# A change to a kernel

A Trainium2 kernel in Tile for eight cores. Each change is traced through the code before it is run; then its result is given, and at the end why.

## The inputs

From the reference program:

~~~python
kernel_name = 'mk_adaln_d1_jaxref_r8_43ea11'
~~~

The reference program's inputs, by name, type and shape, before any split over the cores:

~~~text
L0_attn_x: bfloat16 [4, 512, 256]
L0_attn_wq: bfloat16 [256, 256]
L0_attn_wk: bfloat16 [256, 64]
L0_attn_wv: bfloat16 [256, 64]
L0_attn_wo: bfloat16 [256, 256]
L0_ffn_gate_w: bfloat16 [16, 256]
L0_ffn_expert_up_w: bfloat16 [16, 352, 256]
L0_ffn_expert_down_w: bfloat16 [16, 256, 176]
L0_ffn_shared_up_w: bfloat16 [704, 256]
L0_ffn_shared_down_w: bfloat16 [256, 352]
L0_c: bfloat16 [4, 256]
L0_wmod: bfloat16 [256, 1536]
~~~

## The kernel

This version passes the check below.

~~~python
import contextlib
import math
import ml_dtypes
import numpy as np
import concourse.bass as bass
from concourse import mybir
from concourse.kernels.custom_comms.operand import get_peer_info
from concourse.libnrt import PhysicalAddress, logical_to_physical_core_id
ACT = mybir.ActivationFunctionType
ALU = mybir.AluOpType
AX = mybir.AxisListType
BF = mybir.dt.bfloat16
F32 = mybir.dt.float32
REPEAT = 2
GROUPS = [list(range(8))]
def input_shard_spec():
    return {
        "L0_attn_x": (("core_a", "core_b"), None, None),
        "L0_c": (("core_a", "core_b"), None),
    }
def _tables():
    f = np.arange(64)[None, :]
    p = np.arange(128)[:, None]
    masks = np.stack([2 * f + j >= p for j in range(2)]).astype(np.float32)
    ident = np.eye(128, dtype=np.float32)
    ones8 = np.zeros((128, 4, 32), np.float32)
    for i in range(4):
        ones8[:, i, 8 * i : 8 * i + 8] = 1
    key = np.arange(256)[None, :]
    caps = np.stack([np.where(key <= 2 * p + j, 3.3e38, -3.3e38) for j in range(2)]).astype(np.float32)
    b = ml_dtypes.bfloat16
    return masks.astype(b), ident.astype(b), ones8.reshape(128, 128).astype(b), caps.astype(b)
def kernel(tc, ins, outs):
    nc = tc.nc
    out = outs[0]
    x, c = ins["L0_attn_x"], ins["L0_c"]
    wq, wk, wv, wo = (ins["L0_attn_" + n] for n in ("wq", "wk", "wv", "wo"))
    gate_w, eu, ed = ins["L0_ffn_gate_w"], ins["L0_ffn_expert_up_w"], ins["L0_ffn_expert_down_w"]
    su, sd, wmod = ins["L0_ffn_shared_up_w"], ins["L0_ffn_shared_down_w"], ins["L0_wmod"]
    np_mask, np_id, np_ones8, np_cap = _tables()
    d_mask, d_id = nc.inline_tensor(np_mask, name="t_mask"), nc.inline_tensor(np_id, name="t_id")
    d_ones8 = nc.inline_tensor(np_ones8, name="t_ones")
    d_cap = nc.inline_tensor(np_cap, name="t_cap")
    with (
        tc.sbuf_pool(name="w", bufs=1) as w,
        tc.sbuf_pool(name="st", bufs=4) as st,
        tc.sbuf_pool(name="pp", bufs=8) as pp,
        tc.tile_pool(name="dp", bufs=1, space=bass.MemoryType.DRAM) as dp,
        tc.psum_pool(name="ps", bufs=3) as ps,
        tc.psum_pool(name="pm", bufs=2) as pm,
        contextlib.ExitStack() as es,
    ):
        ET = mybir.EngineType
        es.enter_context(tc.manual_schedule(engines={ET.PE, ET.Activation, ET.DVE, ET.Pool, ET.SP}))
        def S():
            return ps.tile([128, 2, 512], F32, name="s")
        def M(dt=F32):
            return pm.tile([128, 512 if dt == F32 else 1024], dt, name="m")
        xa = w.tile([128, 4, 256], BF, name="xa")
        xv = x[0].rearrange("(k p) d -> p k d", p=128)
        cT = w.tile([128, 2], BF, name="cT")
        wm = w.tile([128, 2, 1536], BF, name="wm")
        wmv = wmod[:, :].rearrange("(k p) n -> p k n", p=128)
        ident = w.tile([128, 128], BF, name="ident")
        ones8 = w.tile([128, 4, 32], BF, name="ones8")
        wqs = w.tile([128, 2, 288], BF, name="wqs")
        nc.vector.memzero(wqs[:, :, 256:288])
        wks = w.tile([128, 2, 64], BF, name="wks")
        wkp = w.tile([128, 2, 8, 32], BF, name="wkp")
        wvs = w.tile([128, 2, 64], BF, name="wvs")
        wos = w.tile([128, 2, 256], BF, name="wos")
        wog = w.tile([128, 2, 256], BF, name="wog")
        mask = w.tile([128, 64], BF, name="mask")
        cap = w.tile([128, 256], BF, name="cap")
        xo = w.tile([128, 2, 256], BF, name="xo")
        wdT = w.tile([128, 9, 256], BF, name="wdT")
        cwB = w.tile([128, 2, 22, 128], BF, name="cwB")
        edt = cwB[0:48].rearrange("p q c n -> p (q c n)")[:, 0:4096].unsqueeze(1)
        gwT = w.tile([128, 2, 16], BF, name="gwT")
        suT = w.tile([128, 2, 704], BF, name="suT")
        euT = w.tile([128, 2, 5632], BF, name="euT")
        edT = w.tile([128, 1, 4096], BF, name="edT")
        nc.sync.dma_start(out=xa[:, 0:2], in_=xv[:, 0:2])
        nc.scalar.dma_start(out=cT[:], in_=c[0].rearrange("(k p) -> p k", p=128))
        nc.gpsimd.dma_start(out=ident[:], in_=d_id[:, :])
        nc.gpsimd.dma_start(out=ones8[:].rearrange("p a b -> p (a b)"), in_=d_ones8[:, :])
        nc.sync.dma_start(out=xa[:, 2:4], in_=xv[:, 2:4])
        nc.scalar.dma_start(out=wm[:, :, 0:512], in_=wmv[:, :, 0:512])
        nc.sync.dma_start(out=wks[:], in_=wk[:, :].rearrange("(k p) n -> p k n", p=128))
        nc.sync.dma_start(out=wqs[:, :, 0:256], in_=wq[:, :].rearrange("(k p) n -> p k n", p=128))
        nc.sync.dma_start(out=wvs[:], in_=wv[:, :].rearrange("(k p) n -> p k n", p=128))
        j = nc.sync.partition_id() % 2
        nc.sync.dma_start(out=mask[:], in_=d_mask[bass.ds(j, 1)].squeeze(0))
        nc.sync.dma_start(out=xo[:], in_=x[0].rearrange("(t p two) d -> two p t d", two=2, p=128)[bass.ds(j, 1)].squeeze(0))
        nc.sync.dma_start(out=wm[:, :, 512:1536], in_=wmv[:, :, 512:1536])
        nc.sync.dma_start(out=wos[:], in_=wo[:, :].rearrange("(k p) n -> p k n", p=128))
        nc.sync.dma_start(out=cap[:], in_=d_cap[bass.ds(j, 1)].squeeze(0))
        nc.sync.dma_start_transpose(out=gwT[:], in_=gate_w[:, :])
        nc.sync.dma_start_transpose(out=suT[:], in_=su[:, :])
        nc.sync.dma_start_transpose(out=euT[:], in_=eu[:, :, :].flatten_outer_dims())
        nc.sync.dma_start_transpose(out=edT[:], in_=ed[:, :, :].flatten_outer_dims()[:, 0:128])
        nc.sync.dma_start_transpose(out=wdT[:, 6:8], in_=sd[:, 0:256])
        nc.sync.dma_start_transpose(out=wdT[0:96, 8:9], in_=sd[:, 256:352])
        nc.sync.dma_start_transpose(out=edt, in_=ed[:, :, :].flatten_outer_dims()[:, 128:176])
        tails = edt[:, 0].rearrange("p (h e d) -> p h e d", h=2, e=8)
        packed = wdT[:, 0:6].rearrange("p (h c) d -> p h c d", h=2)
        for e in range(8):
            r0 = e * 48
            while r0 < e * 48 + 48:
                r1 = min(e * 48 + 48, (r0 // 128 + 1) * 128)
                n = r1 - r0
                nc.sync.dma_start(
                    out=packed[r0 % 128 : r0 % 128 + n, :, r0 // 128], in_=tails[r0 - e * 48 : r1 - e * 48, :, e]
                )
                r0 = r1
        warm = w.tile([128, 512], BF, name="warm")
        nc.vector.memzero(warm[:])
        dum = w.tile([128, 2], F32, name="dum")
        nc.scalar.activation(dum[:], warm[:, 0:2], ACT.Exp)
        nc.vector.memzero(wkp[:])
        ebase = w.tile([128, 16], F32, name="ebase")
        mhalf = w.tile([128, 4], F32, name="mhalf")
        onec = w.tile([128, 1], BF, name="onec")
        nc.gpsimd.memset(onec[:], 1.0)
        gs = w.tile([128, 2, 8], F32, name="gs")
        cwb = w.tile([128, 2, 128], BF, name="cwb")
        nc.gpsimd.memset(mhalf[:], -0.5)
        nc.gpsimd.memset(ebase[:], math.e)
        nc.gpsimd.memset(gs[:], -1e30)
        nc.gpsimd.memset(cwb[:], 0.0)
        vpad = w.tile([128, 4, 8, 160], BF, name="vpad")
        nc.vector.memzero(vpad[:, 0:2].rearrange("p k g c -> p (k g c)").bitcast(F32))
        nc.gpsimd.memset(vpad[:, 2:4].rearrange("p k g c -> p (k g c)").bitcast(F32), 0.0)
        pw = M()
        def dummies(n):
            for _ in range(n):
                nc.tensor.matmul(pw[:], lhsT=warm[:, 0:128], rhs=warm[:], start=True, stop=True)
        dummies(11)
        jpe = nc.tensor.partition_id() % 2
        sc = w.tile([128, 2], F32, name="sc")
        nc.scalar.activation(sc[:], cT[:], ACT.Exp, scale=-1.0)
        scb = w.tile([128, 2, 128], BF, name="scb")
        scv = w.tile([128, 2], BF, name="scv")
        def silu_c():
            nc.vector.tensor_scalar_add(sc[:], sc[:], 1.0)
            yield
            nc.vector.reciprocal(sc[:], sc[:])
            yield
            nc.vector.tensor_mul(scv[:], sc[:], cT[:])
            yield
        mods = w.tile([128, 8], F32, name="mods")
        def mod_mm(m0):
            p = M()
            for a in range(2):
                for dc in range(2):
                    for k in range(2):
                        o = (m0 + a) * 256 + dc * 128
                        nc.tensor.matmul(
                            p[:, 2 * a + dc : 2 * a + dc + 1], lhsT=wm[:, k, o : o + 128], rhs=scv[:, k : k + 1],
                            start=(k == 0), stop=(k == 1),
                        )
            return p
        def mod_evac(dst, p):
            nc.vector.tensor_copy(dst[:, 0:2], p[:, 0:2])
            nc.vector.tensor_scalar_add(dst[:, 2:4], p[:, 2:4], 1.0)
        def ln_stats(src, n, more=lambda: None):
            stt = st.tile([128, n, 6], F32, name="lnst")
            agg = st.tile([128, n, 2], F32, name="lnag")
            for b in range(n):
                nc.vector.bn_stats(out=stt[:, b], in_=src[:, b])
            more()
            for b in range(n):
                nc.vector.bn_aggr(out=agg[:, b], in_=stt[:, b])
            more()
            rs = st.tile([128, n], F32, name="lnrs")
            nc.vector.tensor_scalar_add(rs[:], agg[:, :, 1], 1e-5)
            nc.gpsimd.tensor_tensor(rs[:], rs[:], mhalf[:, 0:n], op=ALU.pow)
            return agg, rs
        def ln_norm(dst, src, n, agg, rs):
            for b in range(n):
                nc.vector.tensor_scalar(
                    dst[:, b], src[:, b], agg[:, b, 0:1], rs[:, b : b + 1], op0=ALU.subtract, op1=ALU.mult
                )
        xn = w.tile([128, 4, 256], BF, name="xn")
        hT = w.tile([128, 2, 256, 2], BF, name="hT")
        hflat = hT[:].rearrange("p c f two -> p c (f two)")
        QT = w.tile([128, 2, 2, 4, 128], BF, name="QT")
        KT = w.tile([128, 2, 512], BF, name="KT")
        def h_transpose(hf):
            if hf == 0:
                pt = ps.tile([128, 2, 1024], BF, name="s")
            else:
                pt = M(BF)[:].rearrange("p (c n) -> p c n", c=2)
            for dc in range(2):
                for kb in range(2):
                    nc.tensor.transpose(
                        pt[:, dc, kb * 128 : (kb + 1) * 128],
                        xn[:, 2 * hf + kb, dc * 128 : (dc + 1) * 128], ident[:],
                    )
            return pt
        def h_evac(hf, pt, dc, eng):
            o, i = hflat[:, dc, hf * 256 : (hf + 1) * 256], pt[:, dc, 0:256]
            if eng == "v":
                nc.vector.tensor_scalar(o, i, mods[:, 2 + dc : 3 + dc], mods[:, dc : dc + 1], op0=ALU.mult, op1=ALU.add)
            else:
                nc.scalar.activation(o, i, ACT.Identity, scale=mods[:, 2 + dc : 3 + dc], bias=mods[:, dc : dc + 1])
        def qk_mm(hf, t):
            p = S()
            for k in range(2):
                nc.tensor.matmul(
                    p[0:128, 1, 0:256], lhsT=wkp[:, k, 4 * t : 4 * t + 4].rearrange("p g d -> p (g d)")[:, 0:128],
                    rhs=hflat[:, k, hf * 256 : (hf + 1) * 256], start=(k == 0), stop=(k == 1),
                )
            for i in range(4):
                o = t * 128 + i * 8
                for k in range(2):
                    nc.tensor.matmul(
                        p[0:128, 0, i * 128 : (i + 1) * 128], lhsT=wqs[:, k, o : o + 128],
                        rhs=hT[:, k, hf * 128 : (hf + 1) * 128, bass.ds(jpe, 1)].squeeze(2),
                        start=(k == 0), stop=(k == 1),
                    )
            return p
        def kB_mm():
            p = M()
            for t in range(2):
                for k in range(2):
                    nc.tensor.matmul(
                        p[0:128, t * 256 : (t + 1) * 256],
                        lhsT=wkp[:, k, 4 * t : 4 * t + 4].rearrange("p g d -> p (g d)")[:, 0:128],
                        rhs=hflat[:, k, 256:512], start=(k == 0), stop=(k == 1),
                    )
            return lambda: nc.vector.tensor_copy(KT[0:128, :, 256:512], p[0:128].rearrange("p (t n) -> p t n", t=2))
        def qB_mm(t):
            p = M()
            for i in range(4):
                o = t * 128 + i * 8
                for k in range(2):
                    nc.tensor.matmul(
                        p[0:128, i * 128 : (i + 1) * 128], lhsT=wqs[:, k, o : o + 128],
                        rhs=hT[:, k, 128:256, bass.ds(jpe, 1)].squeeze(2), start=(k == 0), stop=(k == 1),
                    )
            return lambda: nc.vector.tensor_copy(QT[0:128, 1, t].rearrange("p i q -> p (i q)"), p[0:128])
        def k_evac(hf, t, p):
            nc.vector.tensor_copy(KT[0:128, t, hf * 256 : (hf + 1) * 256], p[0:128, 1, 0:256])
        def q_evac(hf, t, p, eng):
            f = nc.vector.tensor_copy if eng == "v" else nc.scalar.copy
            f(QT[0:128, hf, t].rearrange("p i q -> p (i q)"), p[0:128, 0])
        def v_mm(hf):
            pv = M()
            for kb in range(2):
                for k in range(2):
                    nc.tensor.matmul(
                        pv[:, kb * 64 : (kb + 1) * 64],
                        lhsT=hflat[:, k, (2 * hf + kb) * 128 : (2 * hf + kb + 1) * 128], rhs=wvs[:, k],
                        start=(k == 0), stop=(k == 1),
                    )
            return pv
        def v_evac(hf, pv):
            vc = st.tile([128, 16, 8], BF, name="vc")
            nc.vector.tensor_copy(vc[:].rearrange("p a d -> p (a d)"), pv[:, 0:128])
            nc.gpsimd.tensor_copy(
                vpad[:, 2 * hf : 2 * hf + 2].rearrange("p k g (i c) -> p (k g) i c", c=40)[:, :, :, 0:8],
                vc[:].unsqueeze(2).broadcast_to((128, 16, 4, 8)),
            )
        scale = 1.0 / math.sqrt(8)
        yT = w.tile([128, 2, 2, 128], BF, name="yT")
        def scores(hf, t, kb, mid, pre):
            nq = 64 if kb == 2 * hf + 1 else 128
            ss = []
            for rp in range(2):
                s = S()
                ss.append(s)
            for _ in range(REPEAT if nq == 128 else 1):
                for r in range(4):
                    nc.tensor.matmul(
                        ss[r // 2][:, r % 2, 0 : 4 * nq], lhsT=KT[32 * r : 32 * r + 32, t, kb * 128 : (kb + 1) * 128],
                        rhs=QT[32 * r : 32 * r + 32, hf, t, :, 128 - nq : 128], start=True, stop=True,
                    )
            if pre is not None:
                pre()
            res = []
            for rp in range(2):
                P = pp.tile([128, 2, 512], BF, name="P")
                nc.scalar.activation(P[:, :, 0 : 4 * nq], ss[rp][:, :, 0 : 4 * nq], ACT.Exp, scale=scale)
                if kb >= 2 * hf:
                    pd = P[:, :, 0 : 4 * nq].rearrange("p c (h q) -> p c h q", q=nq)[:, :, :, 0:64]
                    nc.vector.tensor_tensor(
                        pd, pd, mask[:].unsqueeze(1).unsqueeze(1).broadcast_to((128, 2, 4, 64)), op=ALU.mult
                    )
                res.append(P)
                if rp == 0 and mid is not None:
                    mid()
            return res
        def pv(hf, t, kb, Ps, nd, first, last):
            nq = 64 if kb == 2 * hf + 1 else 128
            for i in range(4):
                for a in range(2):
                    for r in range(4):
                        lhsT = vpad[:, kb, 4 * t + r, 32 * i : 32 * i + 32] if a == 0 else ones8[:, i]
                        nc.tensor.matmul(
                            nd[32 * r : 32 * r + 32, a * 256 + 128 - nq : a * 256 + 128], lhsT=lhsT,
                            rhs=Ps[r // 2][:, r % 2, i * nq : (i + 1) * nq],
                            start=(first and i == 0 and a == 0), stop=(last and i == 3),
                            tile_position=(0, 32 * r), skip_group_check=True,
                        )
        stray = w.tile([128, 4, 128], BF, name="stray")
        safe = w.tile([1, 2], mybir.dt.int32, name="safe")
        def check_range(hf):
            pk = M()
            for t in range(2):
                nc.tensor.matmul(pk[0:1, 0:128], lhsT=onec[:], rhs=stray[:, 2 * hf + t], start=(t == 0), stop=(t == 1))
            cnt = st.tile([1, 1], F32, name="cnt")
            nc.vector.tensor_reduce(cnt[:], pk[0:1, 0:128], axis=AX.X, op=ALU.add)
            nc.vector.tensor_scalar(safe[:, hf : hf + 1], cnt[:], 0.0, None, op0=ALU.is_equal)
        def load_ok(hf):
            return nc.values_load(
                safe[:, hf : hf + 1], min_val=0, max_val=1,
                skip_runtime_bounds_check_because="a comparison result, 0 or 1",
            )
        yrow = w.tile([128, 2, 128], BF, name="yrow")
        def safe_attention(hf, ok, more=None):
            nk = 256 * (hf + 1)
            with tc.If(ok < 1, preferred_fallthrough_block=True):
                b0 = M()
                b1 = M() if hf else b0
                sc0 = b0[:, 0:nk]
                pt = b1[:, 256 : 256 + nk // 2].bitcast(BF)
                py = b1[:, 240:248] if hf else b0[:, 400:408]
                with tc.For_i(0, 4) as i:
                    qi = st.tile([128, 2, 128], BF, name="f_q")
                    nc.vector.tensor_copy(qi[:], QT[:, hf, :, bass.ds(i, 1)].squeeze(2))
                    for t in range(2):
                        for r in range(4):
                            nc.tensor.matmul(
                                sc0, lhsT=qi[32 * r : 32 * r + 32, t],
                                rhs=KT[32 * r : 32 * r + 32, t, 0:nk], start=True, stop=True,
                            )
                            sm = st.tile([128, 512], F32, name="f_s")
                            nc.vector.tensor_tensor(sm[:, nk - 256 : nk], sc0[:, nk - 256 : nk], cap[:], op=ALU.min)
                            if hf:
                                nc.vector.tensor_copy(sm[:, 0:256], sc0[:, 0:256])
                            mx = st.tile([128, 1], F32, name="f_m")
                            nc.vector.tensor_reduce(mx[:], sm[:, 0:nk], axis=AX.X, op=ALU.max)
                            nc.vector.tensor_scalar(sm[:, 0:nk], sm[:, 0:nk], mx[:], scale, op0=ALU.subtract, op1=ALU.mult)
                            pr = st.tile([128, 512], BF, name="f_p")
                            nc.gpsimd.tensor_tensor(
                                pr[:, 0:nk], ebase[:, 0:1].broadcast_to((128, nk)), sm[:, 0:nk], op=ALU.pow
                            )
                            dn = st.tile([128, 1], F32, name="f_d")
                            nc.vector.tensor_reduce(dn[:], pr[:, 0:nk], axis=AX.X, op=ALU.add)
                            nc.vector.reciprocal(dn[:], dn[:])
                            for kb in range(nk // 128):
                                nc.tensor.transpose(
                                    pt[:, kb * 128 : (kb + 1) * 128], pr[:, kb * 128 : (kb + 1) * 128], ident[:]
                                )
                            pT = st.tile([128, 512], BF, name="f_pt")
                            nc.vector.tensor_copy(pT[:, 0:nk], pt[:, 0:nk])
                            for kb in range(nk // 128):
                                nc.tensor.matmul(
                                    py, lhsT=pT[:, kb * 128 : (kb + 1) * 128], rhs=vpad[:, kb, 4 * t + r, 0:8],
                                    start=(kb == 0), stop=(kb == nk // 128 - 1),
                                )
                            nc.vector.tensor_scalar(
                                yrow[:, t, bass.ds(32 * r + 8 * i, 8)], py, dn[:], None, op0=ALU.mult
                            )
                for t in range(2):
                    nc.tensor.transpose(pt[:, t * 128 : (t + 1) * 128], yrow[:, t], ident[:])
                nc.vector.tensor_copy(yT[:, :, hf], pt[:, 0:256].rearrange("p (t n) -> p t n", t=2))
                if more is not None:
                    more()
        def normalize(hf, t, nd):
            rec = st.tile([128, 128], F32, name="rec")
            nc.vector.reciprocal(rec[:], nd[:, 256:384])
            nc.vector.tensor_mul(yT[:, t, hf], nd[:, 0:128], rec[:])
            clip = st.tile([128, 128], F32, name="clip")
            def in_range():
                eng = nc.vector if (hf, t) == (1, 1) else nc.gpsimd
                eng.tensor_scalar(clip[:], rec[:], 1e20, 1e-25, op0=ALU.min, op1=ALU.max)
                eng.tensor_tensor(stray[:, 2 * hf + t], clip[:], rec[:], op=ALU.subtract)
            state["chk"].append(in_range)
        steps = []
        for hf in range(2):
            for t in range(2):
                kbs = [0, 1] if hf == 0 else [2, 3, 0, 1]
                for n, kb in enumerate(kbs):
                    steps.append((hf, t, kb, n == 0, n == len(kbs) - 1))
        state = {"pend": [], "nd": None, "chk": []}
        def range_ops():
            while state["chk"]:
                state["chk"].pop(0)()
        def flush_pv(keep):
            while len(state["pend"]) > keep:
                hf, t, kb, first, last, Ps = state["pend"].pop(0)
                if first:
                    state["nd"] = M()
                pv(hf, t, kb, Ps, state["nd"], first, last)
                if last:
                    normalize(hf, t, state["nd"])
        def att_step(n, mid=None, pre=None, lag=2):
            hf, t, kb, first, last = steps[n]
            state["pend"].append((hf, t, kb, first, last, scores(hf, t, kb, mid, pre)))
            flush_pv(lag)
        mods2 = w.tile([128, 4], F32, name="mods2")
        grow = w.tile([128, 2, 256], F32, name="grow")
        gtl = w.tile([128, 2, 16, 48], BF, name="gtl")
        utl = w.tile([128, 2, 16, 48], BF, name="utl")
        sel = w.tile([128, 22 * 128], BF, name="sel")
        def prep_mods():
            mod_evac(mods2, mod_mm(3))
        def prep_row(a):
            m = (2, 5)[a]
            pg = M()
            for k in range(2):
                nc.tensor.matmul(
                    pg[:, 0:256], lhsT=scb[:, k], rhs=wm[:, k, m * 256 : (m + 1) * 256], start=(k == 0), stop=(k == 1)
                )
            g = st.tile([128, 256], F32, name="gfl")
            gsg = st.tile([128, 256], F32, name="gsg")
            gab = st.tile([128, 256], F32, name="gab")
            if a:
                nc.scalar.copy(g[:], pg[:, 0:256])
            else:
                nc.vector.tensor_copy(g[:], pg[:, 0:256])
            yield
            nc.vector.tensor_scalar(gsg[:], g[:], 0.0, 2.0, op0=ALU.is_ge, op1=ALU.mult)
            nc.vector.scalar_tensor_tensor(gab[:], g[:], -1.0, g[:], op0=ALU.mult, op1=ALU.max)
            nc.vector.tensor_scalar_max(gab[:], gab[:], 0.25)
            nc.vector.scalar_tensor_tensor(grow[:, a], gsg[:], 1.0, gab[:], op0=ALU.subtract, op1=ALU.mult)
        def prep_pool():
            nc.gpsimd.tensor_copy(
                sel[:, 0:2048].rearrange("p (e n) -> p e n", n=128), ident[:, 0:16].unsqueeze(2).broadcast_to((128, 16, 128))
            )
            nc.gpsimd.tensor_copy(
                sel[:, 2048:2816].rearrange("p (e n) -> p e n", n=48), ident[:, 0:16].unsqueeze(2).broadcast_to((128, 16, 48))
            )
        def prep_tails(k):
            euv = euT[:].rearrange("p k (e i) -> p k e i", e=16)
            nc.gpsimd.tensor_copy(gtl[:, k], euv[:, k, :, 128:176])
            nc.gpsimd.tensor_copy(utl[:, k], euv[:, k, :, 304:352])
        def prep_wo():
            nc.gpsimd.tensor_tensor(wog[:], wos[:], grow[:, 0].unsqueeze(1).broadcast_to((128, 2, 256)), op=ALU.mult)
        gtf, utf = gtl[:].rearrange("p k e i -> p k (e i)"), utl[:].rearrange("p k e i -> p k (e i)")
        x2 = w.tile([128, 2, 256], F32, name="x2")
        xn2 = w.tile([128, 2, 256], BF, name="xn2")
        h2T = w.tile([128, 2, 2, 128], BF, name="h2T")
        cwT = w.tile([128, 2, 128], BF, name="cwT")
        cwD = [dp.tile([16, 128], BF, name=f"cwD{q}") for q in range(2)]
        def spread_main(q):
            nc.sync.dma_start(out=cwD[q][:], in_=cwT[0:16, q])
            for a in (0, 8):
                nc.sync.dma_start(
                    out=cwB[:, q, a : a + 8].rearrange("p a b -> p (a b)"),
                    in_=cwD[q][a : a + 8].rearrange("a b -> (a b)").unsqueeze(0).broadcast_to((128, 1024)),
                )
        def post(q):
            po = M()
            for t in range(2):
                nc.tensor.matmul(po[:, 0:256], lhsT=yT[:, t, q], rhs=wog[:, t], start=(t == 0), stop=(t == 1))
            yield
            nc.vector.tensor_add(x2[:, q], po[:, 0:256], xo[:, q])
            yield
            yield
            stt = st.tile([128, 6], F32, name="lnst2")
            agg = st.tile([128, 2], F32, name="lnag2")
            rs = st.tile([128, 1], F32, name="lnrs2")
            nc.vector.bn_stats(out=stt[:], in_=x2[:, q])
            yield
            nc.vector.bn_aggr(out=agg[:], in_=stt[:])
            yield
            nc.vector.tensor_scalar_add(rs[:], agg[:, 1:2], 1e-5)
            nc.gpsimd.tensor_tensor(rs[:], rs[:], mhalf[:, 0:1], op=ALU.pow)
            yield
            nc.vector.tensor_scalar(xn2[:, q], x2[:, q], agg[:, 0:1], rs[:], op0=ALU.subtract, op1=ALU.mult)
            yield
            pt = M(BF)
            for dc in range(2):
                nc.tensor.transpose(pt[:, dc * 128 : (dc + 1) * 128], xn2[:, q, dc * 128 : (dc + 1) * 128], ident[:])
            yield
            for dc in range(2):
                nc.vector.tensor_scalar(
                    h2T[:, q, dc], pt[:, dc * 128 : (dc + 1) * 128], mods2[:, 2 + dc : 3 + dc], mods2[:, dc : dc + 1],
                    op0=ALU.mult, op1=ALU.add,
                )
            yield
        def gate_a(q):
            pl = M()
            for dc in range(2):
                nc.tensor.matmul(pl[:, 0:16], lhsT=h2T[:, q, dc], rhs=gwT[:, dc], start=(dc == 0), stop=(dc == 1))
            return pl
        def gate_x(q, pl):
            lg = pl[:, 0:16]
            mx = st.tile([128, 1], F32, name="mx")
            nc.vector.tensor_reduce(mx[:], lg, axis=AX.X, op=ALU.max)
            lm = st.tile([128, 16], F32, name="lm")
            nc.vector.tensor_scalar(lm[:], lg, mx[:], None, op0=ALU.subtract)
            ex = st.tile([128, 16], F32, name="ex")
            nc.gpsimd.tensor_tensor(ex[:], ebase[:], lm[:], op=ALU.pow)
            return lm, ex
        def gate_b(q, lm, ex):
            nc.vector.tensor_reduce(gs[:, q, 0:4], lm[:].rearrange("p (g e) -> p g e", g=4), axis=AX.X, op=ALU.max)
            yield
            m8 = st.tile([128, 8], F32, name="m8")
            gr = st.tile([128, 8], F32, name="gr")
            nc.vector.max(m8[:], gs[:, q])
            nc.vector.memset(m8[:, 2:8], 1.0)
            yield
            nc.vector.match_replace(gr[:], m8[:], gs[:, q], 2.0)
            yield
            nc.vector.tensor_scalar(gr[:, 0:4], gr[:, 0:4], 2.0, -1e30, op0=ALU.not_equal, op1=ALU.mult)
            yield
            msk = st.tile([128, 16], F32, name="msk")
            nc.vector.tensor_tensor(
                msk[:].rearrange("p (g e) -> p g e", g=4), gr[:, 0:4].unsqueeze(2).broadcast_to((128, 4, 4)),
                lm[:].rearrange("p (g e) -> p g e", g=4), op=ALU.add,
            )
            yield
            e8 = st.tile([128, 8], F32, name="e8")
            er = st.tile([128, 16], F32, name="er")
            nc.vector.max(e8[:], msk[:])
            nc.vector.memset(e8[:, 4:8], 1.0)
            yield
            nc.vector.match_replace(er[:], e8[:], msk[:], 2.0)
            yield
            sm = st.tile([128, 1], F32, name="sm")
            nc.vector.tensor_reduce(sm[:], ex[:], axis=AX.X, op=ALU.add)
            cw = st.tile([128, 16], F32, name="cw")
            ws = st.tile([128, 1], F32, name="ws")
            nc.vector.scalar_tensor_tensor(
                cw[:], er[:], 2.0, ex[:], op0=ALU.is_equal, op1=ALU.mult, accum_out=ws[:]
            )
            yield
            yield
            nc.vector.scalar_tensor_tensor(ws[:], sm[:], 1e-20, ws[:], op0=ALU.mult, op1=ALU.add)
            yield
            nc.vector.reciprocal(ws[:], ws[:])
            yield
            nc.vector.tensor_scalar(cwb[:, q, 0:16], cw[:], ws[:], None, op0=ALU.mult)
            yield
        def gate_c(q):
            pc = M(BF)
            nc.tensor.transpose(pc[:, 0:128], cwb[:, q], ident[:])
            return lambda: nc.vector.tensor_copy(cwT[:, q], pc[:, 0:128])
        def spread(q, c0, vec=False):
            n = min(8, 22 - c0)
            pb = S()
            for cc in range(n):
                o = (c0 + cc) * 128
                nc.tensor.matmul(
                    pb[:, cc // 4, (cc % 4) * 128 : (cc % 4 + 1) * 128], lhsT=sel[:, o : o + 128], rhs=cwT[:, q],
                    start=True, stop=True,
                )
            (nc.vector.tensor_copy if vec else nc.scalar.copy)(
                cwB[:, q, c0 : c0 + n].rearrange("p a b -> p (a b)"), pb[:].rearrange("p a b -> p (a b)")[:, 0 : n * 128]
            )
        shared = [(suT, cc * 128, suT, 352 + cc * 128, wdT[: 96 if cc == 2 else 128, 6 + cc], None) for cc in range(3)]
        main = [(euT, e * 352, euT, e * 352 + 176, edT[:, 0, e * 256 : (e + 1) * 256], e) for e in range(16)]
        tail = [(gtf, cc * 128, utf, cc * 128, wdT[:, cc], 16 + cc) for cc in range(6)]
        order = [shared[2]] + shared[0:2] + main + tail
        groups = [order[0:1]] + [order[a : a + 4] for a in range(1, 25, 4)]
        mine = w.tile([128, 2, 256], BF, name="mine")
        avs, late = {}, {}
        def up(q, n, via_act=False):
            g = groups[n]
            m = 96 if len(g) == 1 else 128
            gu = S()
            for b, ch in enumerate(g):
                for a in range(2):
                    for k in range(2):
                        src, o = ch[2 * a], ch[2 * a + 1]
                        po = a * 256 + (b % 2) * 128
                        nc.tensor.matmul(
                            gu[0:m, b // 2, po : po + 128], lhsT=src[:, k, o : o + m], rhs=h2T[:, q, k],
                            start=(k == 0), stop=(k == 1),
                        )
            sg = pp.tile([128, 4, 128], BF, name="sg")
            if (q, n) not in avs:
                avs[q, n] = pp.tile([128, 4, 128], BF, name="av", bufs=14)
            av = avs[q, n]
            nb = len(g)
            hb = (nb + 1) // 2
            wd = min(nb, 2) * 128
            sgv = sg[:].rearrange("p (h b) t -> p h (b t)", h=2)
            avv = av[:].rearrange("p (h b) t -> p h (b t)", h=2)
            nc.scalar.activation(sgv[0:m, 0:hb, 0:wd], gu[0:m, 0:hb, 0:wd], ACT.Silu)
            uv = gu[0:m, 0:hb, 256 : 256 + wd]
            if via_act:
                ub = pp.tile([128, 4, 128], BF, name="ub")
                uv = ub[:].rearrange("p (h b) t -> p h (b t)", h=2)[0:m, 0:hb, 0:wd]
                nc.scalar.copy(uv, gu[0:m, 0:hb, 256 : 256 + wd])
            late[q, n] = lambda: nc.vector.tensor_mul(avv[0:m, 0:hb, 0:wd], sgv[0:m, 0:hb, 0:wd], uv)
        def gated(q, n):
            late[q, n]()
        def weigh(q, n, eng):
            g, av = groups[n], avs[q, n]
            rt = [b for b in range(len(g)) if g[b][5] is not None]
            if rt:
                b0, c0 = rt[0], g[rt[0]][5]
                eng.tensor_tensor(
                    av[:, b0 : len(g)], av[:, b0 : len(g)], cwB[:, q, c0 : c0 + len(rt)], op=ALU.mult
                )
        accs = {}
        def down(q, n, stop=False, cols=slice(0, 256)):
            if q not in accs:
                accs[q] = M()
            g = groups[n]
            m = 96 if len(g) == 1 else 128
            for b, ch in enumerate(g):
                nc.tensor.matmul(
                    accs[q][:, cols], lhsT=avs[q, n][0:m, b], rhs=ch[4][0:m, cols],
                    start=(n == 0 and b == 0), stop=(stop and b == 3), skip_group_check=True,
                )
        def finish(q, cols=slice(0, 256)):
            yq = st.tile([128, 256], F32, name="yq")
            nc.vector.tensor_mul(yq[:, cols], accs[q][:, cols], grow[:, 1, cols])
            nc.vector.tensor_add(mine[:, q, cols], yq[:, cols], x2[:, q, cols])
        got = [w.tile([128, 8, 256], BF, name=f"got{q}") for q in range(2)]
        def collect(q):
            ov = out[:, :, :].rearrange("b (t p two) d -> t p b two d", two=2, t=2)[q]
            recv = cc.sems[q]
            for arm in tc.SwitchCoreId([mybir.EngineType.Pool], n=128):
                rank = arm.logical % 8
                cores = [
                    PhysicalAddress.from_phys(
                        logical_to_physical_core_id(arm.logical - rank + r, arm.node_id_4), node_id=arm.node_id_4
                    )
                    for r in range(8)
                ]
                if rank:
                    peer = get_peer_info(cores[rank], cores[0])
                    cc.remote_dma(
                        got[q][:, rank], mine[:, q], remote_sem=recv, pid=peer.peer_pid,
                        routing_id=peer.peer_routing_id, dma_engine_mask=peer.peer_dma_mask,
                    )
                else:
                    total = sum(get_peer_info(cores[r], cores[0]).peer_dma_mask.bit_count() for r in range(1, 8))
                    cc.wait_inc(recv, total, acquire=[got[q][:]])
            gv = got[q][:].rearrange("p (b two) d -> p b two d", two=2)
            nc.sync.dma_start(out=ov[:, 0, 0], in_=mine[:, q])
            nc.scalar.dma_start(out=ov[:, 0, 1], in_=gv[:, 0, 1])
            nc.sync.dma_start(out=ov[:, 1:4], in_=gv[:, 1:4])
        def nx(g, n):
            for _ in range(n):
                next(g, None)
        csil = silu_c()
        stA = ln_stats(xa[:, 0:2], 2, lambda: nx(csil, 1))
        nx(csil, 1)
        stB = ln_stats(xa[:, 2:4], 2)
        pmod = mod_mm(0)
        nc.gpsimd.tensor_copy(wkp[:, :, :, 0:8], wks[:].rearrange("p k (g d) -> p k g d", d=8))
        ln_norm(xn[:, 0:2], xa[:, 0:2], 2, *stA)
        mod_evac(mods, pmod)
        ptA = h_transpose(0)
        h_evac(0, ptA, 0, "v")
        h_evac(0, ptA, 1, "a")
        ln_norm(xn[:, 2:4], xa[:, 2:4], 2, *stB)
        pA0 = qk_mm(0, 0)
        k_evac(0, 0, pA0)
        q_evac(0, 0, pA0, "a")
        pvA = v_mm(0)
        pA1 = qk_mm(0, 1)
        v_evac(0, pvA)
        ptB = h_transpose(1)
        k_evac(0, 1, pA1)
        q_evac(0, 1, pA1, "v")
        h_evac(1, ptB, 0, "v")
        h_evac(1, ptB, 1, "v")
        nc.gpsimd.tensor_copy(scb[:], scv[:].unsqueeze(2).broadcast_to((128, 2, 128)))
        prep_pool()
        evs = []
        att_step(0, lambda: kB_mm()())
        ev = qB_mm(0)
        att_step(1)
        ev()
        pvB = v_mm(1)
        v_evac(1, pvB)
        att_step(2)
        att_step(3)
        att_step(4)
        att_step(5, lambda: qB_mm(1)(), lag=3)
        r0 = prep_row(0)
        att_step(6, pre=lambda: nx(r0, 2))
        prep_wo()
        att_step(7, pre=prep_mods)
        range_ops()
        att_step(8, pre=lambda: check_range(0))
        ok0 = load_ok(0)
        safe_attention(0, ok0)
        prep_tails(0)
        r1 = prep_row(1)
        p0 = post(0)
        att_step(9, pre=lambda: nx(p0, 5))
        nx(p0, 1)
        prep_tails(1)
        att_step(10, lag=3)
        nx(p0, 1)
        range_ops()
        for q in range(2):
            nc.gpsimd.memset(got[q][:].rearrange("p r d -> p (r d)").bitcast(F32), 0.0)
        att_step(11, pre=lambda: nx(p0, 1), lag=4)
        nx(p0, 1)
        nc.scalar.activation(dum[:], warm[:, 0:2], ACT.Silu)
        flush_pv(1)
        gp, dv = nc.gpsimd, nc.vector
        p1 = post(1)
        up(0, 0)
        flush_pv(0)
        s0 = gate_x(0, gate_a(0))
        g0 = gate_b(0, *s0)
        nx(g0, 1)
        gated(0, 0)
        up(0, 1, via_act=True)
        nx(p1, 1)
        nx(g0, 1)
        nx(p1, 2)
        range_ops()
        gated(0, 1)
        up(0, 2, via_act=True)
        nx(p1, 1)
        nx(g0, 1)
        nx(p1, 1)
        nx(g0, 1)
        nx(p1, 1)
        nx(g0, 1)
        up(0, 3, via_act=True)
        check_range(1)
        gated(0, 2)
        nx(p1, 1)
        nx(g0, 4)
        up(0, 4, via_act=True)
        up(0, 5, via_act=True)
        nx(p1, 2)
        up(0, 6, via_act=True)
        ok1 = load_ok(1)
        safe_attention(1, ok1, lambda: nx(post(1), 20))
        pl = gate_a(1)
        nx(g0, 3)
        up(1, 0, via_act=True)
        gc = gate_c(0)
        s1 = gate_x(1, pl)
        gated(0, 3)
        gc()
        spread_main(0)
        gated(0, 4)
        g1 = gate_b(1, *s1)
        nx(g1, 2)
        up(1, 1, via_act=True)
        nx(g1, 1)
        gated(0, 5)
        nx(r1, 1)
        nx(g1, 2)
        gated(0, 6)
        cc = es.enter_context(
            tc.collective(replica_groups=GROUPS, shared_outs=[got[0][:], got[1][:]], sems=2)
        )
        cc.wait_entry_barrier(synchronizes=[got[0][:], got[1][:]])
        nx(g1, 1)
        gated(1, 0)
        up(1, 2, via_act=True)
        gated(1, 1)
        nx(g1, 20)
        up(1, 3)
        gated(1, 2)
        weigh(0, 2, gp)
        weigh(0, 3, gp)
        weigh(0, 4, gp)
        down(0, 0)
        spread(0, 16)
        gated(1, 3)
        weigh(0, 1, dv)
        up(1, 4)
        gc = gate_c(1)
        gc()
        spread_main(1)
        weigh(0, 5, dv)
        nx(r1, 1)
        gated(1, 4)
        up(1, 5)
        down(0, 1)
        down(0, 2)
        gated(1, 5)
        up(1, 6)
        weigh(0, 6, gp)
        down(0, 3)
        spread(1, 16)
        down(0, 5)
        gated(1, 6)
        weigh(1, 6, dv)
        down(0, 4)
        down(0, 6, stop=True)
        weigh(1, 5, dv)
        weigh(1, 1, dv)
        weigh(1, 2, dv)
        weigh(1, 4, gp)
        finish(0)
        collect(0)
        weigh(1, 3, dv)
        for n in (0, 6, 5, 1, 2):
            down(1, n)
        for cols in (slice(0, 128), slice(128, 256)):
            down(1, 3, cols=cols)
            down(1, 4, stop=True, cols=cols)
            finish(1, cols)
        collect(1)
        es.close()
~~~

## The check

Each version is built for the chip and then run in the instruction-level simulator with its race detector on. The run must end, and the outputs must be finite and agree with the reference within bounds. A version can fail by a data race, a semaphore race, a deadlock, NaN or inf, wrong values, a read of memory that it has not written, or a refusal by the build. The simulator fills memory that was never written with NaN and refuses most reads of bytes that still belong to an earlier tile. Tile gives a tile its slot at its first write; tiles of one tag take their slots in the order in which the code first writes them, while other ready work may be reordered; a deadlock over slots is found when the kernel is built. The race detector takes semaphore waits and drains, with what follows from them, as order. Queue order serves between TensorE's matmuls and transposes, except in the row-tile case below; on another engine it does not order a compute instruction's write after an earlier compute instruction's read, whatever the distance. It also counts as data races, when nothing orders them, two engines on one PSUM bank and 32-partition quadrant, reads included; two matmuls from different row tiles of one tiling mode into one bank and quadrant; and two Pool instructions in which different Q7 cores both read or both write the same 16 partitions, the cores being counted from each operand's start partition. A wait on an engine's compute instruction covers its earlier compute instructions. Most reads of SBUF or PSUM bytes last written under another tensor's name are refused, padding included.

## Change 1, to the kernel above

~~~diff
--- before.py
+++ after.py
@@ -75,7 +75,7 @@
         xo = w.tile([128, 2, 256], BF, name="xo")
         wdT = w.tile([128, 9, 256], BF, name="wdT")
         cwB = w.tile([128, 2, 22, 128], BF, name="cwB")
-        edt = cwB[0:48].rearrange("p q c n -> p (q c n)")[:, 0:4096].unsqueeze(1)
+        edt = cwB[:].rearrange("p q c n -> p (q c n)")[:, 0:4352].unsqueeze(1)
         gwT = w.tile([128, 2, 16], BF, name="gwT")
         suT = w.tile([128, 2, 704], BF, name="suT")
         euT = w.tile([128, 2, 5632], BF, name="euT")
@@ -100,9 +100,10 @@
         nc.sync.dma_start_transpose(out=euT[:], in_=eu[:, :, :].flatten_outer_dims())
         nc.sync.dma_start_transpose(out=edT[:], in_=ed[:, :, :].flatten_outer_dims()[:, 0:128])
         nc.sync.dma_start_transpose(out=wdT[:, 6:8], in_=sd[:, 0:256])
-        nc.sync.dma_start_transpose(out=wdT[0:96, 8:9], in_=sd[:, 256:352])
-        nc.sync.dma_start_transpose(out=edt, in_=ed[:, :, :].flatten_outer_dims()[:, 128:176])
-        tails = edt[:, 0].rearrange("p (h e d) -> p h e d", h=2, e=8)
+        nc.sync.dma_start_transpose(out=edt[:, :, 4096:4352], in_=sd[:, 224:352])
+        nc.sync.dma_start_transpose(out=edt[:, :, 0:4096], in_=ed[:, :, :].flatten_outer_dims()[:, 48:176])
+        nc.sync.dma_start(out=wdT[0:96, 8], in_=edt[32:128, 0, 4096:4352])
+        tails = edt[80:128, 0, 0:4096].rearrange("p (h e d) -> p h e d", h=2, e=8)
         packed = wdT[:, 0:6].rearrange("p (h c) d -> p h c d", h=2)
         for e in range(8):
             r0 = e * 48
@@ -414,17 +415,15 @@
                 nc.tensor.matmul(
                     pg[:, 0:256], lhsT=scb[:, k], rhs=wm[:, k, m * 256 : (m + 1) * 256], start=(k == 0), stop=(k == 1)
                 )
-            g = st.tile([128, 256], F32, name="gfl")
+            g = pg[:, 0:256]
+            if a:
+                g = st.tile([128, 256], F32, name="gfl")[:]
+                nc.scalar.copy(g, pg[:, 0:256])
             gsg = st.tile([128, 256], F32, name="gsg")
             gab = st.tile([128, 256], F32, name="gab")
-            if a:
-                nc.scalar.copy(g[:], pg[:, 0:256])
-            else:
-                nc.vector.tensor_copy(g[:], pg[:, 0:256])
-            yield
-            nc.vector.tensor_scalar(gsg[:], g[:], 0.0, 2.0, op0=ALU.is_ge, op1=ALU.mult)
-            nc.vector.scalar_tensor_tensor(gab[:], g[:], -1.0, g[:], op0=ALU.mult, op1=ALU.max)
-            nc.vector.tensor_scalar_max(gab[:], gab[:], 0.25)
+            yield
+            nc.vector.tensor_scalar(gsg[:], g, 0.0, 2.0, op0=ALU.is_ge, op1=ALU.mult)
+            nc.vector.tensor_scalar(gab[:], g, 0.25, None, op0=ALU.abs_max)
             nc.vector.scalar_tensor_tensor(grow[:, a], gsg[:], 1.0, gab[:], op0=ALU.subtract, op1=ALU.mult)
         def prep_pool():
             nc.gpsimd.tensor_copy(
@@ -677,19 +676,21 @@
         att_step(3)
         att_step(4)
         att_step(5, lambda: qB_mm(1)(), lag=3)
+        att_step(6)
         r0 = prep_row(0)
-        att_step(6, pre=lambda: nx(r0, 2))
+        nx(r0, 1)
+        att_step(7, pre=prep_mods)
+        nx(r0, 1)
+        range_ops()
         prep_wo()
-        att_step(7, pre=prep_mods)
-        range_ops()
         att_step(8, pre=lambda: check_range(0))
         ok0 = load_ok(0)
         safe_attention(0, ok0)
         prep_tails(0)
         r1 = prep_row(1)
         p0 = post(0)
-        att_step(9, pre=lambda: nx(p0, 5))
-        nx(p0, 1)
+        att_step(9, pre=lambda: nx(p0, 1), lag=3)
+        nx(p0, 5)
         prep_tails(1)
         att_step(10, lag=3)
         nx(p0, 1)
~~~

### Trace

1. The diff, hunk by hunk.
   - `edt` becomes a view over all 128 partitions of `cwB`, 4352 columns wide. It was 48 partitions by 4096.
   - The two narrow transposes (96 and 48 source columns) become 128-column transposes of `sd[:, 224:352]` and `ed[..., 48:176]`. A new plain DMA fills `wdT[0:96, 8]`, and `tails` moves to partitions 80 to 127.
   - `prep_row`: for a=0, `g` is now the PSUM tile `pg` itself (pool `pm`, tag "m", bufs=2). The two gab instructions become one `abs_max`.
   - Driver: `att_step(6)` loses its `pre`; `nx(r0, 1)` runs after it, then `att_step(7, pre=prep_mods)`, then the second `nx(r0, 1)`, `range_ops`, `prep_wo`.
   - Driver: `att_step(9)` runs one `p0` stage in `pre` with lag=3, then five stages.

2. `edt` bounds. `cwB` holds 2·22·128 = 5632 elements per partition, so 4352 fits. The piece 4096:4352 starts at byte 8192 of the row, a multiple of 32.

3. Does the wider shared transpose put the right rows in `wdT[:, 8]`? Partition p holds column 224+p, so column 256+m sits at p = 32+m. For m = 0 that is 32, for m = 50 it is 82, and for m = 95 it is 127. `edt[32:128, 0, 4096:4352]` is [96, 256], the shape of `wdT[0:96, 8]`. The contents match the old transpose.

4. The expert tails: partition p holds column 48+p, so columns 128 to 175 land on partitions 80 to 127. `tails = edt[80:128, 0, 0:4096]` has 48 partitions and 2·8·256 = 4096 columns. The e-loop takes row slices 0..47 of it; for e=2 (r0=96) the slices are 0:32 and 32:48, as before. Values agree.

5. Does anything overwrite `cwB` while these copies still read it? Later writers are `spread_main` (DMA) and `spread` (ACT copy), both through the same tile `cwB`. Tile tracks those write-after-read pairs and places the semaphores. All the DMA transposes are still issued by `nc.sync`, a single stream, so the Trainium skill's warning on DMA (two transposing streams corrupt each other) is not met.

6. Arithmetic of `prep_row`. Old: max(max(-g, g), 0.25). New: `abs_max` of g with 0.25, the same number. `gsg` is 2 or 0, so `grow` is ±gab either way. Each new VectorE instruction has one tensor input from PSUM, which the Trainium skill's PSUM page permits. For a=1 `g` is an SBUF tile after `nc.scalar.copy`, as before.

7. How long does `pg` live now for a=0? Before, the generator copied `pg` to `gfl` before its `yield`, and `nx(r0, 2)` ran all of it. Now `nx(r0, 1)` stops at the `yield` with the matmuls traced and no reader of `pg` traced. Its readers (`gsg`, `gab`) are traced only by the second `nx(r0, 1)`, after `att_step(7, pre=prep_mods)` has returned. So `pg` spans that whole step. The question is how many "m" tiles are live there.

8. Run `pend` by hand. PSUM space: `ps` is 3 slots of two banks, `pm` is 2 slots of one, 8 banks in all.
   - att_step(0), (1), lag 2: pend [0, 1].
   - att_step(2): pops 0, nd for (0,0) taken. att_step(3): pops 1, last, normalized. pend [2, 3].
   - att_step(4): pops 2, nd for (0,1) taken. pend [3, 4].
   - att_step(5), lag 3: pend [3, 4, 5], nothing popped. `qB_mm(1)()` takes an "m" slot and evacuates it at once.
   - att_step(6), lag 2: pend [3, 4, 5, 6]. Pops 3, last, so nd(0,1) is read by `normalize`; pops 4, first, so nd(1,0) is taken by `state["nd"] = M()`. pend [5, 6].
   So after att_step(6) one slot holds nd(1,0), still owed the products of steps 5, 6 and 7.

9. Next, `nx(r0, 1)`: `pg = M()` is written by two matmuls and takes the other slot, freed by the reads of nd(0,1). Both slots are now held: nd(1,0) and `pg`.

10. `att_step(7, pre=prep_mods)`: after the score matmuls, `pre()` runs `mod_evac(mods2, mod_mm(3))`. `mod_mm` calls `p = M()` and writes it on PE. That is a third live tile on two slots. Which can be released first?
   - nd(1,0): needs the pv matmuls of 5, 6 and 7. These are traced after `mod_mm` on PE, and `normalize` comes only after step 7 is popped, in att_step(10).
   - `pg`: needs the VectorE reads traced by the second `nx(r0, 1)`. On VectorE these stand behind the two `mod_evac` instructions, which read `p`.

11. Could the scheduler bring the `pg` reads ahead of `mod_evac`? The kernel enters `tc.manual_schedule(engines={ET.PE, ET.Activation, ET.DVE, ET.Pool, ET.SP})`, which names DVE and PE, so both keep the written order. The cycle is then: `mod_mm` (PE) waits for the release of `pg`; that release waits for the `gsg`/`gab` reads; they queue behind `mod_evac`; `mod_evac` waits for `mod_mm`. It depends on no data and no timing.

12. The old order for comparison: in att_step(6) `pre` ran with nd(0,1) and `pg` live, and `pg` was read out before any third `M()`. In att_step(7) only nd(1,0) and `p` were live. The count never passed two, consistent with step 10.

13. The remaining hunk: `att_step(9, lag=3)`. After att_step(7) pend is [6, 7], after 8 [7, 8], and at 9 [7, 8, 9] with nothing popped, so nd(1,0) and `po` are live. `nx(p0, 5)` then reads `po` at its first stage. Six stages in all, as before, and `pt` comes only at the seventh. Two slots suffice here.

14. Weighing. The transposes, the copy into `wdT` and the arithmetic hold up. The one fault is the slot cycle of steps 9 to 11, certain on the written order and found at build time, ahead of any simulated value. The forecast is a deadlock over the "m" slots.

Verdict before the run: it deadlocks (chance of passing: 6 in 100).

### Result

The version deadlocked.

~~~text
concourse.bass_interp.DeadlockException: Deadlock detected!
Tile m_633 (needed by I-634, InstMatmult from kernel.py::159) is waiting for a slot of tag 'm' (without tag= or offset=, a tile's tag is its name) of pool 'pm' (bufs=2); all of that tag's slots are held by m_585, m_618.
If the tiles on a line above must be live at the same time, raise bufs= for their tag or give some of them another tag.
Core 0, ins I-635, InstMatmult from kernel.py::159 deadlocked waiting for instruction I-634, InstMatmult from kernel.py::159 to start in instruction I-635
Core 0, ins I-636, InstMatmult from kernel.py::159 deadlocked waiting for instruction I-635, InstMatmult from kernel.py::159 to start in instruction I-636
Core 0, ins I-640, InstMatmult from kernel.py::159 deadlocked waiting for instruction I-637, InstMatmult from kernels/tile_own_f
~~~

## Trying a fix

Steps 8 to 11 found this fault. `m_633`, needed by I-634, is likely the tile `p` of `mod_mm(3)`; the holders `m_585` and `m_618` are then nd(1,0) and `pg`. A repair can trace the reads of `pg` before `prep_mods`. The message is cut at its end.

~~~diff
--- before.py
+++ after.py
@@ -680,6 +680,5 @@
         r0 = prep_row(0)
         nx(r0, 1)
-        att_step(7, pre=prep_mods)
-        nx(r0, 1)
+        att_step(7, pre=lambda: (nx(r0, 1), prep_mods()))
         range_ops()
         prep_wo()
~~~

The `gsg` and `gab` reads now stand before `mod_mm(3)`, so `p` takes the slot of `pg` beside nd(1,0): two tiles on two slots. Later, `pk`, `b0` and `po` each pair with nd(1,0) alone. Holding step 7 until `att_step(10)` brings the `P` tiles to 8 of 8. What remains is a fault hidden by the build failure, in the moved transposes or in `abs_max`; both look sound. Chance of passing: 87 in 100.

The patched version stopped with an error in the simulator.

~~~text
concourse.bass_interp.WorkerFailure: Worker process crashed during simulation: 1 (exit code 1), 2 (exit code 1), 3 (exit code 1), 4 (exit code 1), 5 (exit code 1), 6 (exit code 1), 7 (exit code 1), 8 (exit code 1)
Worker 1 raised NotImplementedError: DVE TensorScalarPtr out=[dt.float32@gab_622_set:[[256, 128], [1, 256]]] in=[dt.float32@m_618_set:[[512, 128], [1, 256]], 0.25] op0=AluOpType.abs_max reverse0=False op1=AluOpType.bypass reverse1=False apply_transpose=False is_tensor_scalar_addr=False is_scalar_tensor_tensor=False is_tensor_tensor_scan=False negate_second_output=False  update:S[DVE_88]+=2 layer=timed_kernel: abs_max has no VectorE implementation on trn2 (neuron-cc rejects it); use GpSimd
(The other workers' errors are in this exception's `raised`, and on stderr.)
~~~

### A second try, on top of the first

The build now gets past the slots of tag `m`: the first fault is gone, and one that it hid shows. The simulator stops at the instruction that writes `gab_622` from `m_618`, which is `pg` for a=0, with 0.25 and `abs_max`: that operation has no VectorE implementation on trn2. The change set it off with `nc.vector.tensor_scalar(gab[:], g, 0.25, None, op0=ALU.abs_max)`; step 6 checked only its arithmetic. The message's advice, GpSimd, fails here, since `g` is in PSUM for a=0. The old `max(-g, g)` pair would give VectorE two PSUM inputs. A repair can take |g| from VectorE operations with one PSUM input. `gsg` is 2 or 0, so (`gsg` - 1) times `g` is exactly |g|, after which `tensor_scalar_max` applies 0.25. The line serves a=1 too, and no other line uses `abs_max`.

~~~diff
--- before.py
+++ after.py
@@ -424,5 +424,6 @@
             yield
             nc.vector.tensor_scalar(gsg[:], g, 0.0, 2.0, op0=ALU.is_ge, op1=ALU.mult)
-            nc.vector.tensor_scalar(gab[:], g, 0.25, None, op0=ALU.abs_max)
+            nc.vector.scalar_tensor_tensor(gab[:], gsg[:], 1.0, g, op0=ALU.subtract, op1=ALU.mult)
+            nc.vector.tensor_scalar_max(gab[:], gab[:], 0.25)
             nc.vector.scalar_tensor_tensor(grow[:, a], gsg[:], 1.0, gab[:], op0=ALU.subtract, op1=ALU.mult)
         def prep_pool():
~~~

`subtract`, `mult` and the maximum already run on VectorE in this kernel, in the same instruction forms. Multiplying by 1 or -1 is exact, so `grow` keeps its values for both a. The new instruction reads `gsg` from SBUF and `g` as its only PSUM tensor for a=0, and it stays ahead of `mod_mm(3)`, so the slot count stands. The remaining risk is in code not yet simulated, mainly the overlapping transposes and the copies out of `cwB`. Chance of passing: 88 in 100.

The patched version passed the check.

The last run confirms both repairs together: the build places the tag `m` tiles and the outputs agree, though nothing was run on a chip. The patches cure both faults. They give up the single instruction for `gab` and the wait until after step 7 for the reads of `pg`. The first forecast's "both look sound" was false of `abs_max`. The second try's "step 6 checked only its arithmetic" was false too: step 6 also counted the PSUM inputs. The transposes and `lag=3` passed only with the rest, so neither is proven alone.

## Why change 1 failed

Two rules decide the case. By the code and the first message, a third tile of a tag with `bufs=2` cannot be written until a holder's last use is done. Under `tc.manual_schedule` that use must not stand behind an instruction that itself waits for the third tile. Before the change, `nx(r0, 2)` ran inside the `pre` of `att_step(6)`, and `gfl` took the contents of `pg` at once.

The second rule comes from the second message: `abs_max` has no VectorE implementation on trn2. The Trainium skill's PSUM page bars GpSimd from PSUM, so it could not take the instruction for a=0 either. The same page allows a VectorE instruction only one tensor input from PSUM. Before the change the lines kept to the second rule and to this limit: the absolute value came from `mult` and `max`, and `g` was an SBUF tile.

On a chip. The build stops while the instructions are being ordered, so no program exists and nothing reaches a chip.

The trace in hindsight. The forecast of a deadlock was right. Steps 8 to 11 decided it. The second message shows `m_618` to be `pg`; the names of the other two tiles remain likely.

Step 6 missed the second fault: it checked the number that `abs_max` gives and the count of PSUM inputs, not whether VectorE has the operation. Step 14 is therefore false where it calls the slot cycle "The one fault".

Step 13 is false in one count: "`pt` comes only at the seventh". In `post` the seventh call runs the `tensor_scalar` into `xn2`; `pt = M(BF)` is reached on the eighth. The six calls around `att_step(9)` still stop before it, so the conclusion there holds.

The failing version tested neither the transposes nor `lag=3` at `att_step(9)`, since the build stopped. The patched version passed with both kept.

To carry over. When an edit moves a tile's readers past a `yield` or another step under a manual schedule, count the live tiles of that tag at each later first write. Where the new tile would exceed `bufs`, check that some holder's remaining uses neither depend on an instruction that waits for the new tile nor stand behind one on their engine. When an edit swaps in another ALU operation, check that the engine has it, besides checking its arithmetic.
